# A change to a kernel

A Trainium2 kernel in raw Bass. Each change is traced through the code before it is run; then its result is given, and at the end why.

## The inputs

From the reference program:

~~~python
kernel_name = 'mk_gnn_resnorm_d4_gnn_r64_5678f9'
~~~

The reference program's inputs, by name, type and shape:

~~~text
x: float32 [100000, 64]
src: int32 [50000]
dst: int32 [50000]
edge_weight: float32 [50000]
edge_weight_n2: float32 [50000]
L0_gnn_W1_l: float32 [64, 64]
L0_gnn_b1: float32 [64]
L0_gnn_W1_r: float32 [64, 64]
L0_gnn_W2_l: float32 [64, 64]
L0_gnn_b2: float32 [64]
L0_gnn_W2_r: float32 [64, 64]
L1_gnn_W: float32 [64, 64]
L1_gnn_b: float32 [64]
L1_gnn_deg_coeff: float32 [2]
L1_gnn_coeff_param: float32 [3]
L1_gnn_scale_param: float32 [1]
L2_gnn_Wq: float32 [64, 64]
L2_gnn_Wk: float32 [64, 64]
L2_gnn_Wv: float32 [64, 64]
L3_gnn_W: float32 [128, 64]
L3_gnn_b: float32 [64]
~~~

## The kernel

This version passes the check below. Parts that the changes do not touch are left out, as marked.

~~~python
from contextlib import ExitStack
import concourse.bass as bass
from concourse import mybir
ALU = mybir.AluOpType
ACT = mybir.ActivationFunctionType
AX_X = mybir.AxisListType.X
F32 = mybir.dt.float32
I32 = mybir.dt.int32
P = 128
LANES = 125
D = 64
HEADS = 4
DH = D // HEADS
ROW2 = D + HEADS
G = 20
K = 16
SUB = 8
SKIP = 1 << 20
DMA = 16
def at(offset_ap):
    return bass.IndirectOffsetOnAxis(ap=offset_ap, axis=0)
class Memory:
    pass
class Phase(ExitStack):
    def __init__(self, nc, name):
        super().__init__()
        self.nc, self.name, self.sems = nc, name, []
    def sem(self, x):
        self.sems.append(self.nc.alloc_semaphore(self.name + x))
        return self.sems[-1]
    def sb(self, x, shape, dt=F32):
        return self.enter_context(self.nc.sbuf_tensor(self.name + x, shape, dt))
    def bank(self, x):
        return self.enter_context(self.nc.psum_tensor(self.name + x, [P, 512], F32))
    def block(self):
        return self.enter_context(self.nc.Block())
    def __exit__(self, *error):
        ended = super().__exit__(*error)
        if error[0] is None:
            self.nc.clear_and_free_semaphores(self.sems)
            self.nc.all_engine_barrier()
        return ended
def need(engine, sem, value):
    if not isinstance(value, int) or value > 0:
        engine.wait_ge(sem, value)
def rounds(engine, count, stages):
    last = max(lag for _, lag in stages)
    first = 2 + last + last % 2
    def straight(t):
        for f, lag in stages:
            if 0 <= t - lag < count:
                f(t - lag, (t - lag) % 2, (t - lag) // 2)
    assert count % 2 == 0 and count > first
    for t in range(first):
        straight(t)
    with engine.Fori(first // 2, count // 2) as i:
        for k in range(2):
            for f, lag in stages:
                f(2 * i + (k - lag), (k - lag) % 2, i + (k - lag) // 2)
    for t in range(count, count + last):
        straight(t)
def columns(dram):
    return dram.rearrange("(p t) d -> p t d", p=LANES)
def set_up(nc, m, w):
    name = "setup_"
    with Phase(nc, name) as ctx:
        sem, sb, bank = ctx.sem, ctx.sb, ctx.bank
        loaded, cleared, zeroed, zero_tile = sem("loaded"), sem("cleared"), sem("zeroed"), sem("zero_tile")
# ... lines 69 to 89 left out
        def _(sp):
            for tile, src in small:
                sp.dma_start(tile[:, :], src).then_inc(loaded, DMA)
            sp.wait_ge(cleared, 1)
            for tile, src in twice:
                sp.dma_start(tile[0:D, 0:D], src).then_inc(loaded, DMA)
                sp.dma_start(tile[D:P, D:P], src).then_inc(loaded, DMA)
            sp.dma_start(m.wqkv[0:D, 0:D], w["wq"]).then_inc(loaded, DMA)
            sp.dma_start(m.wqkv[D:P, D:2 * D], w["wk"]).then_inc(loaded, DMA)
            sp.dma_start(m.wqkv[D:P, 2 * D:3 * D], w["wv"]).then_inc(loaded, DMA)
            sp.wait_ge(zero_tile, 1)
            sums_d = m.sum_d.rearrange("(p t) d -> p (t d)", p=LANES)
            sums_s = m.sum_s.rearrange("(p t) d -> p (t d)", p=LANES)
            for i in range(16):
                sp.dma_start(sums_d[:, i * zw:(i + 1) * zw], zero[:, 0:zw]).then_inc(zeroed, DMA)
            for i in range(16):
                sp.dma_start(sums_s[:, i * zw2:(i + 1) * zw2], zero[:, 0:zw2]).then_inc(zeroed, DMA)
            sp.wait_ge(zeroed, 32 * DMA)
            sp.wait_ge(loaded, DMA * (len(small) + 2 * len(twice) + 3))
        @block.gpsimd
        def _(pool):
            for tile, _ in twice:
                pool.memset(tile[:, :], 0.0)
            pool.memset(m.wqkv[:, :], 0.0).then_inc(cleared, 1)
            pool.memset(m.ones[:, :], 1.0)
            pool.memset(zero[:, :], 0.0).then_inc(zero_tile, 1)
        @block.scalar
        def _(act):
            act.wait_ge(vec_step, 2)
            act.activation(cexp[:, :], cexp[:, :], ACT.Exp).then_inc(act_done, 1)
            act.activation(sca[:, 0:1], scp[:, :], ACT.Abs).then_inc(act_done, 1)
            act.wait_ge(act_done, 2)
            act.activation(sca[:, 1:2], sca[:, 0:1], ACT.Exp, scale=-1.0).then_inc(act_done, 1)
            act.wait_ge(act_done, 3)
            act.activation(sca[:, 2:3], sca[:, 1:2], ACT.Ln, bias=1.0).then_inc(act_done, 1)
        @block.vector
        def _(vec):
            vec.wait_ge(loaded, DMA * (len(small) + 2 * len(twice) + 3))
            vec.tensor_reduce(cmax[:, :], coef[:, :], AX_X, ALU.max).then_inc(vec_step, 1)
            vec.wait_ge(vec_step, 1)
            vec.tensor_scalar(cexp[:, :], coef[:, :], cmax[:, 0:1], None, ALU.subtract).then_inc(vec_step, 1)
            vec.wait_ge(act_done, 1)
            vec.tensor_reduce(csum[:, :], cexp[:, :], AX_X, ALU.add).then_inc(vec_step, 1)
            vec.wait_ge(vec_step, 3)
            vec.reciprocal(csum[:, :], csum[:, :]).then_inc(vec_step, 1)
            vec.wait_ge(act_done, 4)
            vec.scalar_tensor_tensor(out=scp[:, :], in0=scp[:, :], scalar=0.0, in1=sca[:, 2:3],
                                     op0=ALU.max, op1=ALU.add).then_inc(vec_step, 1)
            vec.wait_ge(vec_step, 5)
            vec.tensor_scalar(m.mix[:, :], cexp[:, :], csum[:, 0:1], scp[:, 0:1], ALU.mult, ALU.mult)
def sort_edges(nc, m, name, key_in, other_in, weights, key_out, other_out, base_out):
    E = key_in.shape[0]
# ... lines 142 to 144 left out
    W = n // P
    LW = W.bit_length() - 1
    LN_ = n.bit_length() - 1
    blocks = W // P
    full, rest = E // W, E % W
    with Phase(nc, name) as ctx:
        sem, sb, bank = ctx.sem, ctx.sb, ctx.bank
        loaded, prepared, act_done, vec_step = sem("loaded"), sem("prepared"), sem("act_done"), sem("vec_step")
# ... lines 153 to 160 left out
        ps = [ctx.enter_context(nc.psum_tensor(f"{name}ps{i}", [P, W], F32)) for i in range(3)]
# ... lines 162 to 175 left out
        def halves(ap, stride):
            v = ap.rearrange("p (a two r) -> p a two r", two=2, r=stride)
            return v[:, :, 0, :], v[:, :, 1, :]
        def halves2(ap, stride):
            v = ap.rearrange("p l (a two r) -> p l a two r", two=2, r=stride)
            return v, None
# ... lines 182 to 184 left out
        def _(sp):
            sp.wait_ge(padded, 2 + len(floats))
            for tile, src in ints + floats:
                sp.dma_start(tile[0:full, :], src[0:full * W].rearrange("(p c) -> p c", p=full)).then_inc(loaded, DMA)
                if rest:
                    sp.dma_start(tile[full:full + 1, 0:rest], src[full * W:E].rearrange("(p c) -> p c", p=1)).then_inc(loaded, DMA)
            sp.wait_ge(prepared, 2)
            outs = [(ki, key_out), (oi, other_out)] + ([(wa, base_out)] if weights else [])
            for tile, dst in outs:
                sp.dma_start(dst[0:full * W].rearrange("(p c) -> p c", p=full), tile[0:full, :]).then_inc(stored, DMA)
                if rest:
                    sp.dma_start(dst[full * W:E].rearrange("(p c) -> p c", p=1), tile[full:full + 1, 0:rest]).then_inc(stored, DMA)
            sp.wait_ge(stored, DMA * len(outs) * (2 if rest else 1))
        @block.gpsimd
        def _(pool):
            pool.memset(ki[:, :], SKIP).then_inc(padded, 1)
            pool.memset(oi[:, :], 0).then_inc(padded, 1)
            for tile, _ in floats:
                pool.memset(tile[:, :], 0.0).then_inc(padded, 1)
        n_loads = (2 + len(floats)) * (2 if rest else 1)
        @block.scalar
        def _(act):
            if weights:
                act.wait_ge(vec_step, 1)
                act.activation(az[:, :], z[:, :], ACT.Abs).then_inc(act_done, 1)
                act.wait_ge(act_done, 1)
                act.activation(az[:, :], az[:, :], ACT.Exp, scale=-1.0).then_inc(act_done, 1)
                act.wait_ge(act_done, 2)
                act.activation(az[:, :], az[:, :], ACT.Ln, bias=1.0).then_inc(act_done, 1)
            act.wait_ge(prepared, 1)
            cur, swaps, turns = 0, 0, 0
            for s in steps:
                if s[0] == "swap":
                    if swaps:
                        act.wait_ge(swapped, 3 * swaps)
                    if turns:
                        act.wait_ge(copied, turns)
                    act.copy(load[1 - cur][:, :, :], load[cur][:, :, :]).then_inc(act_done, 1)
                    cur, swaps = 1 - cur, swaps + 1
                elif s[0] == "turn":
                    turns += 1
        @block.tensor
        def _(pe):
            cur, swaps, turns, flips = 0, 0, 0, 0
            pe.wait_ge(prepared, 1)
            for s in steps:
                if s[0] == "swap":
                    cur, swaps = 1 - cur, swaps + 1
                elif s[0] == "flip":
                    flips += 1
                else:
                    pe.wait_ge(swapped, 3 * swaps)
                    if turns % 2 == 0:
                        pe.wait_ge(flipped, flips)
                    if turns:
                        pe.wait_ge(copied, turns)
                    for b in range(blocks):
                        c = slice(b * P, (b + 1) * P)
                        pe.transpose(ps[0][:, c], key[cur][:, c], m.ident[:, :])
                        pe.transpose(ps[1][:, c], load[cur][:, 0, c], m.ident[:, :])
                        t = pe.transpose(ps[2][:, c], load[cur][:, 1, c], m.ident[:, :])
                    t.then_inc(turned, 1)
                    turns += 1
        @block.vector
        def _(vec):
            vec.wait_ge(loaded, DMA * n_loads)
            if weights:
                vec.tensor_scalar(z[:, :], wb[:, :], m.deg[:, 0:1], m.deg[:, 1:2], ALU.mult, ALU.add).then_inc(vec_step, 1)
                vec.wait_ge(act_done, 3)
                vec.wait_ge(vec_step, 1)
                vec.scalar_tensor_tensor(out=z[:, :], in0=z[:, :], scalar=0.0, in1=az[:, :],
                                         op0=ALU.max, op1=ALU.add).then_inc(vec_step, 1)
                vec.wait_ge(vec_step, 2)
                vec.tensor_tensor(z[:, :], z[:, :], wa[:, :], ALU.mult).then_inc(vec_step, 1)
# ... lines 259 to 268 left out
            for s in steps:
# ... lines 270 to 299 left out
                else:
# ... lines 301 to 311 left out
                    vec.wait_ge(act_done, base_act + swaps + 1)
                    vec.wait_ge(vec_step, (4 if weights else 0) + swaps + 1)
                    for l in range(2):
                        plo, phi = halves(load[cur][:, l, :], s[1])
# ... lines 316 to 323 left out
def edge_plan(nc, m, name, key_dram, columns_f, plan, fields, carry_mask, fix_idx, fix_inv):
    EC = m.ecols
    with Phase(nc, name) as ctx:
        sem, sb, bank = ctx.sem, ctx.sb, ctx.bank
        loaded, step, turned, next_set = sem("loaded"), sem("step"), sem("turned"), sem("next_set")
        ki = sb("ki", [LANES, EC], I32)
        nxt_i, nxt = sb("nxt_i", [LANES, 1], I32), sb("nxt", [LANES, 1])
        key, same, on = sb("key", [LANES, EC]), sb("same", [LANES, EC]), sb("on", [LANES, EC])
        ones, cnt, first = sb("ones", [LANES, EC]), sb("cnt", [LANES, EC]), sb("first", [LANES, EC])
        bc = sb("bc", [LANES, LANES])
        t1, t2, t3 = sb("t1", [LANES, 1]), sb("t2", [LANES, 1]), sb("t3", [LANES, 1])
# ... lines 335 to 342 left out
        def _(sp):
            sp.dma_start(ki[:, :], lanes(key_dram)).then_inc(loaded, DMA)
            for f, (src, _) in columns_f.items():
                sp.dma_start(others[f][:, :], lanes(src)).then_inc(loaded, DMA)
            sp.wait_ge(next_set, 1)
            sp.dma_start(nxt_i[0:LANES - 1, :], lanes(key_dram)[1:LANES, 0:1],
                         allow_slow_non_contiguous=True).then_inc(loaded, DMA)
        @block.vector
        def _(vec):
            count = 0
            def did(ins):
                nonlocal count
                ins.then_inc(step, 1)
                count += 1
                vec.wait_ge(step, count)
            vec.memset(nxt_i[:, :], -1).then_inc(next_set, 1)
            vec.memset(same[:, 0:1], 0.0)
            did(vec.memset(ones[:, :], 1.0))
            vec.wait_ge(loaded, DMA * (2 + len(columns_f)))
            vec.tensor_copy(nxt[:, :], nxt_i[:, :])
            did(vec.tensor_copy(key[:, :], ki[:, :]))
            vec.tensor_tensor(same[:, 1:EC], key[:, 1:EC], key[:, 0:EC - 1], ALU.is_equal)
            vec.tensor_tensor(on[:, 0:EC - 1], key[:, 1:EC], key[:, 0:EC - 1], ALU.is_equal)
            vec.tensor_tensor(on[:, EC - 1:EC], key[:, EC - 1:EC], nxt[:, :], ALU.is_equal)
            vec.tensor_scalar(first[:, :], key[:, :], key[:, 0:1], None, ALU.is_equal)
            vec.tensor_tensor(t1[:, :], key[:, 0:1], key[:, EC - 1:EC], ALU.is_equal)
            did(vec.tensor_scalar(bc[:, :], m.ones[0:LANES, 0:LANES], key[:, 0:1], None, ALU.mult))
            vec.scalar_tensor_tensor(out=field("to"), in0=by_chunk(on), scalar=float(SKIP), in1=by_chunk(key),
                                     op0=ALU.mult, op1=ALU.add)
            vec.tensor_copy(field("same"), by_chunk(same))
            for f, tile in others.items():
                vec.tensor_copy(field(f), by_chunk(tile))
            vec.tensor_tensor_scan(cnt[:, :], same[:, :], ones[:, :], 0.0, ALU.mult, ALU.add)
            did(vec.tensor_tensor(t1[:, :], t1[:, :], on[:, EC - 1:EC], ALU.mult))
            did(vec.scalar_tensor_tensor(out=t2[:, :], in0=t1[:, :], scalar=float(SKIP), in1=key[:, 0:1],
                                         op0=ALU.mult, op1=ALU.add))
            vec.tensor_copy(fix_idx[:, :], t2[:, :])
            vec.wait_ge(turned, 1)
            did(vec.scalar_tensor_tensor(out=carry_mask[:, :], in0=psb[0:LANES, 0:LANES], scalar=key[:, EC - 1:EC],
                                         in1=m.before[:, :], op0=ALU.is_equal, op1=ALU.mult))
            vec.wait_ge(turned, 2)
            did(vec.tensor_copy(t3[:, :], psc[0:LANES, 0:1]))
            did(vec.scalar_tensor_tensor(out=cnt[:, :], in0=first[:, :], scalar=t3[:, 0:1], in1=cnt[:, :],
                                         op0=ALU.mult, op1=ALU.add))
            vec.tensor_reduce(t1[:, :], first[:, :], AX_X, ALU.add)
            did(vec.reciprocal(cnt[:, :], cnt[:, :]))
            did(vec.tensor_tensor(t1[:, :], t1[:, :], t3[:, :], ALU.add))
            if fix_inv is not None:
                vec.tensor_copy(field("inv"), by_chunk(cnt))
                did(vec.reciprocal(fix_inv[:, :], t1[:, :]))
        @block.tensor
        def _(pe):
            pe.wait_ge(step, 3)
            pe.transpose(psb[0:LANES, 0:LANES], bc[:, :], m.ident[0:LANES, 0:LANES]).then_inc(turned, 1)
            pe.wait_ge(step, 6)
            pe.matmul(psc[0:LANES, 0:1], carry_mask[:, :], cnt[:, EC - 1:EC], start=True, stop=True).then_inc(turned, 1)
def edge_phase(nc, m, name, kind, tables, plan, fields, sums, carry_mask, fix_idx, fix_inv=None):
    NCH = m.ecols // G
    NI = NCH // 2
    NF = len(fields)
    NG = fields.index("to")
    NS = NF - NG - 1
    flag = lambda f: fields.index(f) - NG - 1
    W = tables[0].shape[1]
    mean, cosine, heads = kind == "mean", kind == "cosine", kind == "heads"
    width = D if mean else ROW2
    SW = ROW2 if heads else D
    GATHERED = DMA * G * NG
    SCATTERED = DMA * G
    QC = 4
    T = G // QC
    with Phase(nc, name) as ctx:
        sem, sb, bank = ctx.sem, ctx.sb, ctx.bank
# ... lines 416 to 424 left out
        fix = sb("fix", [LANES, width])
        chain = sb("chain", [LANES, 2, G, D]) if mean else out
        source = rows if mean else out
        ps_c = bank("ps_c")
        begun = sem("begun")
        if mean:
            scaled = sem("scaled")
        else:
            step, act_math = sem("step"), sem("act_math")
            turned, turned_copied, projected, proj_copied, proj_used = sem("turned"), sem("turned_copied"), sem("projected"), sem("proj_copied"), sem("proj_used")
            projection = m.wg if cosine else m.wqkv
            PW = projection.shape[1]
            prod = sb("prod", [LANES, G, D])
            turned_rows = sb("turned_rows", [P, 2, QC * LANES])
            proj = sb("proj", [LANES, 2, G, PW])
            ps_t = [bank("ps_t0"), bank("ps_t1")]
            ps_q = [bank(f"ps_q{i}") for i in range(4)]
        if cosine:
            sq_read, biased = sem("sq_read"), sem("biased")
            sq = sb("sq", [LANES, G, 2 * D])
            dot, nrm, sim, att = sb("dot", [LANES, G]), sb("nrm", [LANES, G, 2]), sb("sim", [LANES, 2, G]), sb("att", [LANES, G])
        if heads:
            att, wts = sb("att", [LANES, G * HEADS]), sb("wts", [LANES, G * HEADS])
        block = ctx.block()
        @block.gpsimd
        def _(pool):
            def gathers(c, h, u):
                need(pool, from_ready, c + 1)
                need(pool, rows_used, c - 1)
                pool.sem_inc(begun)
                for g in range(NG):
                    for j in range(G):
                        pool.indirect_dma_start(out=rows[:, h, j, g * W:(g + 1) * W], out_offset=None,
                                                in_=tables[g], in_offset=at(idx_from[:, h, g, j:j + 1])
                                                ).then_inc(gathered[h], DMA)
            def scatters(c, h, u):
                need(pool, flags_ready, c + 1)
                if mean:
                    need(pool, scaled, c + 1)
                else:
                    need(pool, scan, G * c + G + 1)
                pool.sem_inc(begun)
                for j in range(G):
                    pool.indirect_dma_start(out=sums, out_offset=at(idx_to[:, h, j:j + 1]), in_=out[:, h, j, :],
                                            in_offset=None, bounds_check=m.nodes - 1, oob_is_err=False
                                            ).then_inc(scattered[h], DMA)
            pool.memset(fix[:, :], 0.0).then_inc(fix_clear, 1)
            rounds(pool, NCH, [(gathers, 0), (scatters, 1)])
            for h in range(2):
                pool.wait_ge(scattered[h], SCATTERED * NI)
            pool.wait_ge(fix_clear, 1)
            pool.indirect_dma_start(out=fix[:, :], out_offset=None, in_=sums, in_offset=at(fix_idx[:, 0:1]),
                                    bounds_check=m.nodes - 1, oob_is_err=False).then_inc(fix_in, DMA)
            pool.wait_ge(fixed, 1)
            pool.indirect_dma_start(out=sums, out_offset=at(fix_idx[:, 0:1]), in_=fix[:, :], in_offset=None,
                                    bounds_check=m.nodes - 1, oob_is_err=False).then_inc(fix_out, DMA)
            pool.wait_ge(fix_out, DMA)
        @block.scalar
        def _(act):
            def stage_from(c, h, u):
                need(act, gathered[h], GATHERED * u)
                act.copy(idx_from[:, h, :, :], plan[:, c, 0:NG, :]).then_inc(from_ready, 1)
            def stage_flags(c, h, u):
                need(act, scattered[h], SCATTERED * u)
                act.copy(idx_to[:, h, :], plan[:, c, NG, :])
                act.copy(flags[:, h, :, :], plan[:, c, NG + 1:NF, :]).then_inc(flags_ready, 1)
            def copy_projections(c, h, q):
                for n in (2 * q, 2 * q + 1):
                    need(act, projected, 2 * T * c + n + 1)
                    if n == 0:
                        need(act, proj_used, c - 1)
                    act.copy(proj[:, h, 2 * n:2 * n + 2, :],
                             ps_q[(2 * T * h + n) % 4][0:LANES, :].rearrange("p (a b) -> p a b", a=2)[:, :, 0:PW]
                             ).then_inc(proj_copied, 1)
            def lengths(c, h, u):
                need(act, biased, c + 1)
                need(act, sq_read, c)
                act.activation(sq[:, :, :], proj[:, h, :, :], ACT.Square).then_inc(act_math, 1)
                need(act, sq_read, c + 1)
                act.activation(nrm[:, :, :], nrm[:, :, :], ACT.Sqrt).then_inc(act_math, 1)
            def projections(c, h, u):
                for q in range(T):
                    need(act, turned, T * c + q + 1)
                    need(act, projected, 2 * (T * c + q - 1))
                    act.copy(turned_rows[:, (T * h + q) % 2, :], ps_t[(T * h + q) % 2][:, 0:QC * LANES]).then_inc(turned_copied, 1)
                    if q:
                        copy_projections(c, h, q - 1)
                copy_projections(c, h, T - 1)
            def exponentials(c, h, u):
                need(act, step, 5 * c + 3)
                act.activation(wts[:, :], att[:, :], ACT.Exp).then_inc(act_math, 1)
            own = [(projections, 0), (lengths, 0)] if cosine else [(projections, 0), (exponentials, 0)] if heads else []
            rounds(act, NCH, [(stage_from, 0), (stage_flags, 0)] + own)
        @block.tensor
        def _(pe):
            def turn(c, h, q):
                need(pe, turned_copied, T * c + q - 1)
                for r in range(QC):
                    ins = pe.transpose(ps_t[(T * h + q) % 2][:, r * LANES:(r + 1) * LANES], rows[:, h, QC * q + r, :],
                                       m.ident[0:LANES, 0:LANES])
                ins.then_inc(turned, 1)
            def project(c, h, q):
                need(pe, turned_copied, T * c + q + 1)
                for n in (2 * q, 2 * q + 1):
                    need(pe, proj_copied, 2 * T * c + n - 3)
                    for r in range(2):
                        col = (n % 2) * 2 + r
                        ins = pe.matmul(ps_q[(2 * T * h + n) % 4][0:LANES, r * 256:r * 256 + PW],
                                        turned_rows[:, (T * h + q) % 2, col * LANES:(col + 1) * LANES],
                                        projection[:, :], start=True, stop=True)
                    ins.then_inc(projected, 1)
            def project_chunk(c, h, u):
                need(pe, gathered[h], GATHERED * (u + 1))
                turn(c, h, 0)
                for q in range(1, T):
                    turn(c, h, q)
                    project(c, h, q - 1)
                need(pe, turned, T * (c + 1))
                pe.nop().then_inc(rows_used, 1)
                project(c, h, T - 1)
            if not mean:
                rounds(pe, NCH, [(project_chunk, 0)])
            pe.wait_ge(scan, G * NCH + 1)
            pe.matmul(ps_c[0:LANES, 0:SW], carry_mask[:, :], chain[:, 1, G - 1, 0:SW], start=True, stop=True).then_inc(carried, 1)
        @block.vector
        def _(vec):
            STEPS = {"mean": 0, "cosine": 8, "heads": 5}[kind]
            def messages(c, h, u):
                n = 0
                def did(ins):
                    nonlocal n
                    n += 1
                    ins.then_inc(step, 1)
                    need(vec, step, STEPS * c + n)
                if cosine:
                    wr, wc = proj[:, h, :, 0:D], proj[:, h, :, D:2 * D]
                    vec.wait_ge(proj_copied, 2 * T * (c + 1))
                    both = proj[:, h, :, :].rearrange("p g (a d) -> p (g a) d", a=2)
                    vec.tensor_tensor(both, both, m.bg[:, :].unsqueeze(1).to_broadcast([LANES, 2 * G, D]), ALU.add
                                      ).then_inc(biased, 1)
                    vec.wait_ge(biased, c + 1)
                    did(vec.tensor_tensor(prod[:, :, :], wr, wc, ALU.mult))
                    vec.tensor_reduce(dot[:, :], prod[:, :, :], AX_X, ALU.add)
                    vec.wait_ge(act_math, 2 * c + 1)
                    vec.tensor_reduce(nrm[:, :, :], sq[:, :, :].rearrange("p g (a d) -> p g a d", a=2), AX_X, ALU.add).then_inc(sq_read, 1)
                    vec.wait_ge(act_math, 2 * c + 2)
                    did(vec.tensor_tensor(att[:, :], nrm[:, :, 0], nrm[:, :, 1], ALU.mult))
                    did(vec.tensor_scalar(att[:, :], att[:, :], 1e-8, None, ALU.max))
                    did(vec.reciprocal(att[:, :], att[:, :]))
                    did(vec.tensor_tensor(dot[:, :], dot[:, :], att[:, :], ALU.mult))
                    vec.tensor_scalar(sim[:, 0, :], dot[:, :], 0.0, m.mix[:, 0:1], ALU.max, ALU.mult)
                    did(vec.tensor_scalar(sim[:, 1, :], dot[:, :], 0.0, m.mix[:, 1:2], ALU.min, ALU.mult))
                    did(vec.tensor_tensor(att[:, :], sim[:, 0, :], sim[:, 1, :], ALU.add))
                    did(vec.tensor_tensor(att[:, :], att[:, :], flags[:, h, flag("base"), :], ALU.mult))
                    need(vec, scattered[h], SCATTERED * u)
                    vec.tensor_tensor(out[:, h, :, 0:D], wc, att[:, :].unsqueeze(2).to_broadcast([LANES, G, D]), ALU.mult
                                      ).then_inc(proj_used, 1)
                    vec.wait_ge(proj_used, c + 1)
                if heads:
                    vec.wait_ge(proj_copied, 2 * T * (c + 1))
                    did(vec.tensor_tensor(prod[:, :, :], proj[:, h, :, 0:D], proj[:, h, :, D:2 * D], ALU.mult))
                    did(vec.tensor_reduce(att[:, :], prod[:, :, :].rearrange("p g (a d) -> p (g a) d", a=HEADS), AX_X, ALU.add))
                    did(vec.tensor_scalar(att[:, :], att[:, :], 10.0, -10.0, ALU.min, ALU.max))
                    vec.wait_ge(act_math, c + 1)
                    need(vec, scattered[h], SCATTERED * u)
                    did(vec.tensor_copy(out[:, h, :, D:ROW2], wts[:, :].rearrange("p (g a) -> p g a", a=HEADS)))
                    did(vec.tensor_copy(prod[:, :, :].rearrange("p g (a d) -> p (g a) d", a=HEADS),
                                        wts[:, :].unsqueeze(2).to_broadcast([LANES, G * HEADS, DH])))
                    vec.tensor_tensor(out[:, h, :, 0:D], proj[:, h, :, 2 * D:3 * D], prod[:, :, :], ALU.mult).then_inc(proj_used, 1)
                    vec.wait_ge(proj_used, c + 1)
                assert n == STEPS, n
            def chunk(c, h, u):
# ... lines 597 to 599 left out
                for j in range(G):
                    prev = chain[:, 1 - h, G - 1, 0:SW] if j == 0 else chain[:, h, j - 1, 0:SW]
                    vec.wait_ge(scan, G * c + j + 1)
                    vec.scalar_tensor_tensor(out=chain[:, h, j, 0:SW], in0=prev, scalar=flags[:, h, flag("same"), j:j + 1],
                                             in1=source[:, h, j, 0:SW], op0=ALU.mult, op1=ALU.add).then_inc(scan, 1)
                if mean:
                    vec.wait_ge(scan, G * c + G + 1)
                    vec.nop().then_inc(rows_used, 1)
                    need(vec, scattered[h], SCATTERED * u)
                    vec.tensor_tensor(out[:, h, :, :], chain[:, h, :, :],
                                      flags[:, h, flag("inv"), :].unsqueeze(2).to_broadcast([LANES, G, D]), ALU.mult
                                      ).then_inc(scaled, 1)
            if not mean:
                vec.memset(out[:, 0, :, :], 0.0)
            vec.memset(chain[:, 1, :, :], 0.0).then_inc(scan, 1)
            rounds(vec, NCH, [(chunk, 0)])
            vec.wait_ge(fix_in, DMA)
            vec.wait_ge(carried, 1)
            if mean:
                vec.scalar_tensor_tensor(out=fix[:, 0:SW], in0=ps_c[0:LANES, 0:SW], scalar=fix_inv[:, 0:1], in1=fix[:, 0:SW],
                                         op0=ALU.mult, op1=ALU.add).then_inc(fixed, 1)
            else:
                vec.tensor_tensor(fix[:, 0:SW], ps_c[0:LANES, 0:SW], fix[:, 0:SW], ALU.add).then_inc(fixed, 1)
def node_phase(nc, m, name, kind, loads, weights, bias, dst):
    NCH = m.tcols // K
    relu, unit, cosine, heads, plain = (kind == k for k in ("relu", "unit", "cosine", "heads", "plain"))
    products = not heads
    S = K // SUB
    PAIRS = SUB // 2
    ow = dst.shape[1]
    LOADED = DMA * 2
    with Phase(nc, name) as ctx:
        sem, sb, bank = ctx.sem, ctx.sb, ctx.bank
        loaded, stored = [sem("loaded0"), sem("loaded1")], [sem("stored0"), sem("stored1")]
        out_ready = sem("out_ready")
        if products:
            turned, turned_copied, multiplied, evacuated = sem("turned"), sem("turned_copied"), sem("multiplied"), sem("evacuated")
            TURNED = len(weights)
            tcp = sb("tcp", [P, 2, TURNED, PAIRS, LANES])
            ps_t = [[bank(f"ps_t{b}{e}") for e in range(TURNED)] for b in range(2)]
            ps_o = [bank("ps_o0"), bank("ps_o1")]
        tin = [sb(f"in{n}", [LANES, 2, K, t.shape[1]]) for n, t in enumerate(loads)]
        out = sb("out", [LANES, 2, K, ow])
        raw = sb("raw", [LANES, 2, K, D])
        if not relu:
            raw_ready, xs_ready, var_ready, rooted = sem("raw_ready"), sem("xs_ready"), sem("var_ready"), sem("rooted")
            rstd_ready, xn_ready, step, fin = sem("rstd_ready"), sem("xn_ready"), sem("step"), sem("fin")
            xs, xn = sb("xs", [LANES, 2, K, D]), sb("xn", [LANES, 2, K, D])
            st = sb("st", [LANES, 2, K, nc.vector.BN_STATS_DIM])
            msum, mdif, var = sb("msum", [LANES, 2, K]), sb("mdif", [LANES, K]), sb("var", [LANES, 2, K])
            rstd, shift = sb("rstd", [LANES, 2, K]), sb("shift", [LANES, 2, K])
            eps = sb("eps", [LANES, 1])
        if unit:
            x_loaded = [sem("x_loaded0"), sem("x_loaded1")]
            squared, length_sq, length, unit_ready, unit_step, scaled = sem("squared"), sem("length_sq"), sem("length"), sem("unit_ready"), sem("unit_step"), sem("scaled")
            sq, ss, rlen = sb("sq", [LANES, K, D]), sb("ss", [LANES, 2, K]), sb("rlen", [LANES, 2, K])
        if heads:
            rden, rden_step, divided = sb("rden", [LANES, 2, K * HEADS]), sem("rden_step"), sem("divided")
        block = ctx.block()
        in_cols = [columns(t) for t in loads]
        out_cols = columns(dst)
        wide = lambda t, h: t[:, h, :].unsqueeze(2).to_broadcast([LANES, K, D])
        LAG = 6 if unit else 3 if relu else 4 if heads else 5
        @block.sync
        def _(sp):
            def load(c, h, u):
                if products:
                    need(sp, turned, S * (c - 1))
                if not relu and not unit:
                    need(sp, xs_ready, c - 1)
                for t, cols in zip(tin[0:2], in_cols):
                    sp.dma_start(t[:, h, :, :], cols[:, bass.ds(c * K, K), :]).then_inc(loaded[h], DMA)
            def load_x(c, h, u):
                need(sp, xs_ready, c - 1)
                sp.dma_start(tin[2][:, h, :, :], in_cols[2][:, bass.ds(c * K, K), :]).then_inc(x_loaded[h], DMA)
            def store(c, h, u):
                need(sp, out_ready, c + 1)
                sp.dma_start(out_cols[:, bass.ds(c * K, K), :], out[:, h, :, :]).then_inc(stored[h], DMA)
            rounds(sp, NCH, [(load, 0)] + ([(load_x, 2)] if unit else []) + [(store, LAG)])
            for h in range(2):
                sp.wait_ge(stored[h], DMA * (NCH // 2))
        @block.tensor
        def _(pe):
            def turn(s):
                def stage(c, h, u):
                    need(pe, loaded[h], LOADED * (u + 1))
                    need(pe, turned_copied, S * c + s - 1)
                    for e in range(TURNED):
                        for q in range(PAIRS):
                            col = SUB * s + 2 * q
                            ins = pe.transpose(ps_t[s % 2][e][:, q * LANES:(q + 1) * LANES],
                                               tin[e][:, h, col:col + 2, :].rearrange("p a d -> p (a d)"),
                                               m.ident[0:LANES, 0:LANES])
                    ins.then_inc(turned, 1)
                return stage
            def multiply(s):
                def stage(c, h, u):
                    need(pe, turned_copied, S * c + s + 1)
                    need(pe, evacuated, S * c + s - 1)
                    for q in range(PAIRS):
                        for e in range(TURNED):
                            ins = pe.matmul(ps_o[s % 2][0:LANES, q * P:(q + 1) * P], tcp[:, s % 2, e, q, :],
                                            weights[e][:, :], start=(e == 0), stop=(e == TURNED - 1))
                    ins.then_inc(multiplied, 1)
                return stage
            if products:
                rounds(pe, NCH, [(turn(0), 0), (multiply(0), 1), (turn(1), 0), (multiply(1), 1)])
        @block.scalar
        def _(act):
            def copy_turned(s):
                def stage(c, h, u):
                    need(act, turned, S * c + s + 1)
                    need(act, multiplied, S * c + s - 1)
                    for e in range(TURNED):
                        ins = act.copy(tcp[:, s % 2, e, :, :],
                                       ps_t[s % 2][e][:, 0:PAIRS * LANES].rearrange("p (a b) -> p a b", a=PAIRS))
                    ins.then_inc(turned_copied, 1)
                return stage
            def square(c, h, u):
                need(act, raw_ready, c + 1)
                need(act, length_sq, c)
                act.activation(sq[:, :, :], raw[:, h, :, :], ACT.Square).then_inc(squared, 1)
            def root_length(c, h, u):
                need(act, length_sq, c + 1)
                act.activation(ss[:, h, :], ss[:, h, :], ACT.Sqrt).then_inc(length, 1)
            def root_variance(c, h, u):
                need(act, var_ready, c + 1)
                act.activation(var[:, h, :], var[:, h, :], ACT.Sqrt, bias=eps[:, 0:1], scale=1.0 / D).then_inc(rooted, 1)
            if relu:
                rounds(act, NCH, [(copy_turned(0), 0), (copy_turned(1), 0)])
            elif unit:
                rounds(act, NCH, [(copy_turned(0), 0), (copy_turned(1), 0), (square, 2), (root_length, 2), (root_variance, 3)])
            elif plain or cosine:
                rounds(act, NCH, [(copy_turned(0), 0), (copy_turned(1), 0), (root_variance, 2)])
            else:
                rounds(act, NCH, [(root_variance, 1)])
        @block.gpsimd
        def _(pool):
            def unit_sum(c, h, u):
                need(pool, unit_ready, c + 1)
                need(pool, x_loaded[h], DMA * (u + 1))
                need(pool, var_ready, c - 1)
                need(pool, xn_ready, c - 1)
                pool.tensor_tensor(xs[:, h, :, :], raw[:, h, :, :], wide(rlen, h), ALU.mult).then_inc(scaled, 1)
                need(pool, scaled, c + 1)
                pool.tensor_tensor(xs[:, h, :, :], xs[:, h, :, :], tin[2][:, h, :, :], ALU.add).then_inc(xs_ready, 1)
            def plain_sum(c, h, u):
                need(pool, raw_ready, c + 1)
                need(pool, var_ready, c - 1)
                need(pool, xn_ready, c - 1)
                other = tin[0][:, h, :, :] if plain else tin[1][:, h, :, 0:D]
                pool.tensor_tensor(xs[:, h, :, :], raw[:, h, :, :], other, ALU.add).then_inc(xs_ready, 1)
            def divide(c, h, u):
                need(pool, raw_ready, c + 1)
                need(pool, xs_ready, c - 1)
                pool.tensor_tensor(raw[:, h, :, :].rearrange("p k (a d) -> p k a d", a=HEADS),
                                   tin[1][:, h, :, 0:D].rearrange("p k (a d) -> p k a d", a=HEADS),
                                   rden[:, h, :].rearrange("p (k a) -> p k a", a=HEADS).unsqueeze(3).to_broadcast([LANES, K, HEADS, DH]),
                                   ALU.mult).then_inc(divided, 1)
            def normalise(c, h, u):
                need(pool, rstd_ready, c + 1)
                need(pool, out_ready, c - 1)
                pool.tensor_tensor(xn[:, h, :, :], xs[:, h, :, :], wide(rstd, h), ALU.mult).then_inc(xn_ready, 1)
            if not relu:
                first = divide if heads else plain_sum
                rounds(pool, NCH, [(normalise, 4), (unit_sum, 2)] if unit else
                       [(first, 0), (normalise, 1)] if heads else [(normalise, 3), (first, 1)])
        @block.vector
        def _(vec):
            def chain(counter, per_chunk, c):
                n = 0
                def did(ins):
                    nonlocal n
                    n += 1
                    ins.then_inc(counter, 1)
                    need(vec, counter, per_chunk * c + n)
                return did
            def evacuate(c, h, u):
                if not relu:
                    need(vec, xs_ready, c - 1)
                for s in range(S):
                    need(vec, multiplied, S * c + s + 1)
                    vec.tensor_tensor(raw[:, h, SUB * s:SUB * (s + 1), :],
                                      ps_o[s % 2][0:LANES, :].rearrange("p (a d) -> p a d", d=D),
                                      bias[:, :].unsqueeze(1).to_broadcast([LANES, SUB, D]), ALU.add).then_inc(evacuated, 1)
                need(vec, evacuated, S * (c + 1))
                if unit or plain:
                    vec.nop().then_inc(raw_ready, 1)
            def leaky(c, h, u):
                need(vec, stored[h], DMA * u)
                vec.scalar_tensor_tensor(out=out[:, h, :, :], in0=raw[:, h, :, :], scalar=0.01, in1=raw[:, h, :, :],
                                         op0=ALU.mult, op1=ALU.max).then_inc(out_ready, 1)
            def add_product(c, h, u):
                vec.scalar_tensor_tensor(out=raw[:, h, :, :], in0=raw[:, h, :, :], scalar=m.mix[:, 2:3],
                                         in1=tin[0][:, h, :, :], op0=ALU.mult, op1=ALU.add).then_inc(raw_ready, 1)
            def invert_weights(c, h, u):
                need(vec, loaded[h], LOADED * (u + 1))
                need(vec, divided, c - 1)
                vec.tensor_scalar(rden[:, h, :].rearrange("p (k a) -> p k a", a=HEADS), tin[1][:, h, :, D:ROW2], 1e-8, None,
                                  ALU.add).then_inc(rden_step, 1)
                need(vec, rden_step, c + 1)
                vec.reciprocal(rden[:, h, :], rden[:, h, :]).then_inc(raw_ready, 1)
            def add_x(c, h, u):
                need(vec, divided, c + 1)
                need(vec, xn_ready, c - 1)
                vec.tensor_tensor(xs[:, h, :, :], raw[:, h, :, :], tin[0][:, h, :, :], ALU.add).then_inc(xs_ready, 1)
            def sum_squares(c, h, u):
                need(vec, squared, c + 1)
                vec.tensor_reduce(ss[:, h, :], sq[:, :, :], AX_X, ALU.add).then_inc(length_sq, 1)
            def invert_length(c, h, u):
                need(vec, length, c + 1)
                vec.tensor_scalar(rlen[:, h, :], ss[:, h, :], 1e-12, None, ALU.max).then_inc(unit_step, 1)
                need(vec, unit_step, c + 1)
                vec.reciprocal(rlen[:, h, :], rlen[:, h, :]).then_inc(unit_ready, 1)
            def statistics(c, h, u):
                did = chain(step, 4, c)
                need(vec, xs_ready, c + 1)
                for j in range(K):
                    ins = vec.bn_stats(st[:, h, j, :], xs[:, h, j, :])
                did(ins)
                vec.tensor_tensor(msum[:, h, :], st[:, h, :, 1], st[:, h, :, 4], ALU.add)
                vec.tensor_tensor(var[:, h, :], st[:, h, :, 2], st[:, h, :, 5], ALU.add)
                did(vec.tensor_tensor(mdif[:, :], st[:, h, :, 1], st[:, h, :, 4], ALU.subtract))
                did(vec.tensor_tensor(mdif[:, :], mdif[:, :], mdif[:, :], ALU.mult))
                did(vec.scalar_tensor_tensor(out=var[:, h, :], in0=mdif[:, :], scalar=D / 4.0, in1=var[:, h, :],
                                             op0=ALU.mult, op1=ALU.add))
                vec.nop().then_inc(var_ready, 1)
            def invert_deviation(c, h, u):
                need(vec, rooted, c + 1)
                need(vec, xn_ready, c - 1)
                vec.reciprocal(rstd[:, h, :], var[:, h, :]).then_inc(fin, 1)
                need(vec, fin, c + 1)
                vec.scalar_tensor_tensor(out=shift[:, h, :], in0=msum[:, h, :], scalar=-0.5, in1=rstd[:, h, :],
                                         op0=ALU.mult, op1=ALU.mult).then_inc(rstd_ready, 1)
            def shift_out(c, h, u):
                need(vec, xn_ready, c + 1)
                need(vec, rstd_ready, c + 1)
                need(vec, stored[h], DMA * u)
                vec.tensor_tensor(out[:, h, :, :], xn[:, h, :, :], wide(shift, h),
                                  ALU.add).then_inc(out_ready, 1)
            if not relu:
                vec.memset(eps[:, :], 1e-5)
            if relu:
                rounds(vec, NCH, [(evacuate, 1), (leaky, 1)])
            if unit:
                rounds(vec, NCH, [(evacuate, 1), (invert_deviation, 4), (sum_squares, 2), (invert_length, 2), (statistics, 3),
                                  (shift_out, 4)])
            if plain:
                rounds(vec, NCH, [(evacuate, 1), (invert_deviation, 3), (statistics, 2), (shift_out, 3)])
            if cosine:
                rounds(vec, NCH, [(evacuate, 1), (add_product, 1), (invert_deviation, 3), (statistics, 2), (shift_out, 3)])
            if heads:
                rounds(vec, NCH, [(add_x, 1), (statistics, 1), (invert_weights, 0), (invert_deviation, 1), (shift_out, 2)])
def gnn_kernel(nc, w, out):
    m = Memory()
    m.nodes, m.edges = w["x"].shape[0], w["src"].shape[0]
    assert m.nodes % LANES == 0 and m.edges % LANES == 0
    m.tcols, m.ecols = m.nodes // LANES, m.edges // LANES
    assert m.tcols % (2 * K) == 0 and m.ecols % (2 * G) == 0
    NCH = m.ecols // G
    with ExitStack() as ctx:
        def dram(name, shape, dt=F32):
            return nc.dram_tensor(name, shape, dt, kind="Internal").ap()
        sb = lambda x, shape, dt=F32: ctx.enter_context(nc.sbuf_tensor(x, shape, dt))
        m.sum_d, m.sum_s = dram("sum_d", (m.nodes, D)), dram("sum_s", (m.nodes, ROW2))
        h1, x1, x2, x3 = (dram(n, (m.nodes, D)) for n in ("h1", "x1", "x2", "x3"))
        s_key, s_other, s_base = dram("s_key", (m.edges,), I32), dram("s_other", (m.edges,), I32), dram("s_base", (m.edges,))
        m.ident, m.before, m.sgn = sb("ident", [P, P]), sb("before", [LANES, LANES]), sb("sgn", [P, 8])
        m.ones = sb("ones", [P, P])
        m.deg, m.mix = sb("deg", [P, 2]), sb("mix", [LANES, 3])
        m.b1, m.b2, m.bg, m.b3 = (sb(b, [LANES, D]) for b in ("b1", "b2", "bg", "b3"))
        m.w1l, m.w1r, m.w2l, m.w2r, m.wg, m.w3x, m.w3m = (
            sb(n, [P, P]) for n in ("w1l", "w1r", "w2l", "w2r", "wg", "w3x", "w3m"))
        m.wqkv = sb("wqkv", [P, 3 * D])
        by_dst, by_src = ["from", "to", "same", "inv"], ["from_a", "from_b", "to", "same", "base"]
        plan_d = sb("plan_d", [LANES, NCH, len(by_dst), G])
        plan_s = sb("plan_s", [LANES, NCH, len(by_src), G])
        mask_d, mask_s = sb("mask_d", [LANES, LANES]), sb("mask_s", [LANES, LANES])
        fix_d, fix_s = sb("fix_d", [LANES, 1], I32), sb("fix_s", [LANES, 1], I32)
        inv_d = sb("inv_d", [LANES, 1])
        set_up(nc, m, w)
        edge_plan(nc, m, "plan_dst_", w["dst"], {"from": (w["src"], I32)}, plan_d, by_dst, mask_d, fix_d, inv_d)
        sort_edges(nc, m, "sort_src_", w["src"], w["dst"], (w["edge_weight"], w["edge_weight_n2"]), s_key, s_other, s_base)
        edge_plan(nc, m, "plan_src_", s_key, {"from_a": (s_key, I32), "from_b": (s_other, I32), "base": (s_base, F32)},
                  plan_s, by_src, mask_s, fix_s, None)
        edge_phase(nc, m, "e0_", "mean", [w["x"]], plan_d, by_dst, m.sum_d, mask_d, fix_d, inv_d)
        node_phase(nc, m, "n0_", "relu", [w["x"], m.sum_d], (m.w1r, m.w1l), m.b1, h1)
        edge_phase(nc, m, "e1_", "mean", [h1], plan_d, by_dst, m.sum_d, mask_d, fix_d, inv_d)
        node_phase(nc, m, "n1_", "unit", [h1, m.sum_d, w["x"]], (m.w2r, m.w2l), m.b2, x1)
        edge_phase(nc, m, "e2_", "cosine", [x1, x1], plan_s, by_src, m.sum_s, mask_s, fix_s)
        node_phase(nc, m, "n2_", "cosine", [x1, m.sum_s], (m.wg,), m.bg, x2)
        edge_phase(nc, m, "e3_", "heads", [x2, x2], plan_s, by_src, m.sum_s, mask_s, fix_s)
        node_phase(nc, m, "n3_", "heads", [x2, m.sum_s], None, None, x3)
        edge_phase(nc, m, "e4_", "mean", [x3], plan_d, by_dst, m.sum_d, mask_d, fix_d, inv_d)
        node_phase(nc, m, "n4_", "plain", [x3, m.sum_d], (m.w3x, m.w3m), m.b3, out)
def kernel(x, src, dst, edge_weight, edge_weight_n2, L0_gnn_W1_l, L0_gnn_b1, L0_gnn_W1_r, L0_gnn_W2_l, L0_gnn_b2,
           L0_gnn_W2_r, L1_gnn_W, L1_gnn_b, L1_gnn_deg_coeff, L1_gnn_coeff_param, L1_gnn_scale_param, L2_gnn_Wq,
# ... lines 897 to 915 left out
    w = {k: nc.dram_tensor(f"in_{k}", a.shape, mybir.dt.from_np(a.dtype), kind="ExternalInput").ap()
         for k, a in arrays.items()}
    out = nc.dram_tensor("out_0", x.shape, F32, kind="ExternalOutput").ap()
# ... lines 919 to 922 left out
~~~

## The check

Each version is built for the chip and then run in the instruction-level simulator with its race detector on. The run must end, and the outputs must be finite and agree with the reference within bounds. A version can fail by a data race, a semaphore race, a deadlock, NaN or inf, wrong values, a read of memory that it has not written, or a refusal by the build. The simulator fills memory that was never written with NaN and refuses most reads of bytes that still belong to an earlier tile.

## Change 1, to the kernel above

~~~diff
--- before.py
+++ after.py
@@ -649,6 +649,8 @@
             msum, mdif, var = sb("msum", [LANES, 2, K]), sb("mdif", [LANES, K]), sb("var", [LANES, 2, K])
             rstd, shift = sb("rstd", [LANES, 2, K]), sb("shift", [LANES, 2, K])
             eps = sb("eps", [LANES, 1])
+        if cosine:
+            prod = sb("prod", [LANES, K, D])
         if unit:
             x_loaded = [sem("x_loaded0"), sem("x_loaded1")]
             squared, length_sq, length, unit_ready, unit_step, scaled = sem("squared"), sem("length_sq"), sem("length"), sem("unit_ready"), sem("unit_step"), sem("scaled")
@@ -665,8 +667,10 @@
             def load(c, h, u):
                 if products:
                     need(sp, turned, S * (c - 1))
-                if not relu and not unit:
+                if heads:
                     need(sp, xs_ready, c - 1)
+                if plain or cosine:
+                    need(sp, raw_ready, c - 1)
                 for t, cols in zip(tin[0:2], in_cols):
                     sp.dma_start(t[:, h, :, :], cols[:, bass.ds(c * K, K), :]).then_inc(loaded[h], DMA)
             def load_x(c, h, u):
@@ -728,7 +732,7 @@
             if relu:
                 rounds(act, NCH, [(copy_turned(0), 0), (copy_turned(1), 0)])
             elif unit:
-                rounds(act, NCH, [(copy_turned(0), 0), (copy_turned(1), 0), (square, 2), (root_length, 2), (root_variance, 3)])
+                rounds(act, NCH, [(root_variance, 4), (copy_turned(0), 0), (copy_turned(1), 0), (square, 2), (root_length, 2)])
             elif plain or cosine:
                 rounds(act, NCH, [(copy_turned(0), 0), (copy_turned(1), 0), (root_variance, 2)])
             else:
@@ -743,12 +747,11 @@
                 pool.tensor_tensor(xs[:, h, :, :], raw[:, h, :, :], wide(rlen, h), ALU.mult).then_inc(scaled, 1)
                 need(pool, scaled, c + 1)
                 pool.tensor_tensor(xs[:, h, :, :], xs[:, h, :, :], tin[2][:, h, :, :], ALU.add).then_inc(xs_ready, 1)
-            def plain_sum(c, h, u):
-                need(pool, raw_ready, c + 1)
-                need(pool, var_ready, c - 1)
-                need(pool, xn_ready, c - 1)
-                other = tin[0][:, h, :, :] if plain else tin[1][:, h, :, 0:D]
-                pool.tensor_tensor(xs[:, h, :, :], raw[:, h, :, :], other, ALU.add).then_inc(xs_ready, 1)
+            def first_sum(c, h, u):
+                need(pool, loaded[h], LOADED * (u + 1))
+                need(pool, xs_ready, c - 1)
+                other = bias[:, :].unsqueeze(1).to_broadcast([LANES, K, D]) if plain else tin[1][:, h, :, 0:D]
+                pool.tensor_tensor(raw[:, h, :, :], tin[0][:, h, :, :], other, ALU.add).then_inc(raw_ready, 1)
             def divide(c, h, u):
                 need(pool, raw_ready, c + 1)
                 need(pool, xs_ready, c - 1)
@@ -761,9 +764,8 @@
                 need(pool, out_ready, c - 1)
                 pool.tensor_tensor(xn[:, h, :, :], xs[:, h, :, :], wide(rstd, h), ALU.mult).then_inc(xn_ready, 1)
             if not relu:
-                first = divide if heads else plain_sum
                 rounds(pool, NCH, [(normalise, 4), (unit_sum, 2)] if unit else
-                       [(first, 0), (normalise, 1)] if heads else [(normalise, 3), (first, 1)])
+                       [(divide, 0), (normalise, 1)] if heads else [(normalise, 3), (first_sum, 0)])
         @block.vector
         def _(vec):
             def chain(counter, per_chunk, c):
@@ -775,23 +777,32 @@
                     need(vec, counter, per_chunk * c + n)
                 return did
             def evacuate(c, h, u):
-                if not relu:
+                if unit:
                     need(vec, xs_ready, c - 1)
+                if plain or cosine:
+                    need(vec, raw_ready, c + 1)
+                if cosine:
+                    need(vec, xs_ready, c)
+                if plain:
+                    need(vec, xn_ready, c - 1)
                 for s in range(S):
                     need(vec, multiplied, S * c + s + 1)
-                    vec.tensor_tensor(raw[:, h, SUB * s:SUB * (s + 1), :],
-                                      ps_o[s % 2][0:LANES, :].rearrange("p (a d) -> p a d", d=D),
-                                      bias[:, :].unsqueeze(1).to_broadcast([LANES, SUB, D]), ALU.add).then_inc(evacuated, 1)
+                    cols = slice(SUB * s, SUB * (s + 1))
+                    target = xs[:, h, cols, :] if plain else prod[:, cols, :] if cosine else raw[:, h, cols, :]
+                    other = raw[:, h, cols, :] if plain else bias[:, :].unsqueeze(1).to_broadcast([LANES, SUB, D])
+                    vec.tensor_tensor(target, ps_o[s % 2][0:LANES, :].rearrange("p (a d) -> p a d", d=D), other, ALU.add
+                                      ).then_inc(evacuated, 1)
                 need(vec, evacuated, S * (c + 1))
                 if unit or plain:
-                    vec.nop().then_inc(raw_ready, 1)
+                    vec.nop().then_inc(raw_ready if unit else xs_ready, 1)
             def leaky(c, h, u):
                 need(vec, stored[h], DMA * u)
                 vec.scalar_tensor_tensor(out=out[:, h, :, :], in0=raw[:, h, :, :], scalar=0.01, in1=raw[:, h, :, :],
                                          op0=ALU.mult, op1=ALU.max).then_inc(out_ready, 1)
             def add_product(c, h, u):
-                vec.scalar_tensor_tensor(out=raw[:, h, :, :], in0=raw[:, h, :, :], scalar=m.mix[:, 2:3],
-                                         in1=tin[0][:, h, :, :], op0=ALU.mult, op1=ALU.add).then_inc(raw_ready, 1)
+                need(vec, xn_ready, c - 1)
+                vec.scalar_tensor_tensor(out=xs[:, h, :, :], in0=prod[:, :, :], scalar=m.mix[:, 2:3],
+                                         in1=raw[:, h, :, :], op0=ALU.mult, op1=ALU.add).then_inc(xs_ready, 1)
             def invert_weights(c, h, u):
                 need(vec, loaded[h], LOADED * (u + 1))
                 need(vec, divided, c - 1)
@@ -845,9 +856,9 @@
                 rounds(vec, NCH, [(evacuate, 1), (invert_deviation, 4), (sum_squares, 2), (invert_length, 2), (statistics, 3),
                                   (shift_out, 4)])
             if plain:
-                rounds(vec, NCH, [(evacuate, 1), (invert_deviation, 3), (statistics, 2), (shift_out, 3)])
+                rounds(vec, NCH, [(invert_deviation, 3), (evacuate, 1), (statistics, 2), (shift_out, 3)])
             if cosine:
-                rounds(vec, NCH, [(evacuate, 1), (add_product, 1), (invert_deviation, 3), (statistics, 2), (shift_out, 3)])
+                rounds(vec, NCH, [(invert_deviation, 3), (evacuate, 1), (add_product, 1), (statistics, 2), (shift_out, 3)])
             if heads:
                 rounds(vec, NCH, [(add_x, 1), (statistics, 1), (invert_weights, 0), (invert_deviation, 1), (shift_out, 2)])
 def gnn_kernel(nc, w, out):
~~~

### Trace

1. Hunks in order.
- New SBUF tile `prod` [125,16,64] F32 in the cosine node phase.
- `load`: heads keeps the `xs_ready` wait; plain and cosine now wait on `raw_ready` for c-1.
- Unit ScalarE list: `root_variance` goes from lag 3, last, to lag 4, first.
- Pool: `plain_sum` (raw+other into xs) becomes `first_sum` (tin[0]+other into raw), which waits on `loaded[h]` and `xs_ready`. Its lag goes from 1 to 0.
- `evacuate`: new waits. The target is xs (plain), prod (cosine) or raw. The nop increments `xs_ready` in plain.
- `add_product`: reads prod and raw, writes xs, increments `xs_ready`, waits on `xn_ready`.
- Vector lists for plain and cosine: `invert_deviation` moves in front of `evacuate`.
- The left-out lines of `set_up`, `chunk`, `edge_plan` and `kernel` are not touched.

2. Space. `prod` takes 16*64*4 = 4096 B per partition. The cosine node has inputs 8192+8704 B and tcp 2*1*4*125*4 = 4000 B. The unit node has inputs 3*8192 B, tcp 8000 B, and sq 4096 B where cosine has prod. The other large tiles match, so cosine stays below the unit phase, which holds the same persistent tiles. The name is `n2_prod`, distinct from `e2_prod`.

3. Arithmetic.
- Cosine before: ((ps+bias)*mix2 + tin0) + tin1[0:D]. Now prod = ps+bias, raw = tin0 + tin1[0:D], xs = prod*mix2 + raw. Same sum.
- Plain before: (ps+bias)+tin0. Now raw = tin0+bias and xs = ps+raw. Same sum.
- Unit and relu still take target raw and other bias.
- Is any new operand illegal? `first_sum` on Pool has only SBUF operands (tin, `bias`, raw). Vector reads one PSUM tensor and one SBUF tensor, all starting at partition 0. No narrow write to PSUM appears.

4. Can `load` overwrite tin early? load(c) fills slot c%2, last used by c-2. `need(sp, turned, S * (c - 1))` covers PE's reads. `need(sp, raw_ready, c - 1)` covers `first_sum(c-2)`, whose increment sits on the Pool instruction that reads tin[0], and tin[1] in cosine. For c=2 the values are turned 2 and raw_ready 1: chunk 0 exactly. Pool is a new waiter on `loaded[h]`. Could load(c+2) increments meet its wait for 32*(u+1)? They are issued only after raw_ready c+1 and turned 2(c+1), so both waiters have already passed.

5. Is raw[h] safe? first_sum(c) waits on `xs_ready` at c-1, so chunk c-2 is finished.
- In plain the increment is a nop, but it follows `need(vec, evacuated, S * (c + 1))`, which waits for the instructions that read raw. That is a completion, not just an issue.
- In cosine the increment is on add_product itself, the reader of raw.
- First read: evacuate(c) waits on `raw_ready` at c+1, so the Pool write exists first. In cosine that wait also precedes add_product(c).

6. Is xs[h] safe without Pool's `var_ready` wait? The xs writer is now Vector. Statistics(c-2) runs at vector step c and waits on `step` after its last bn_stats; evacuate(c) is at step c+1. The other reader, normalise(c-2), is covered by `need(vec, xn_ready, c - 1)`, in evacuate for plain and in add_product for cosine. Statistics(c) waits on `xs_ready` at c+1. For c=0 the nop or add_product has given 1.

7. prod has one slot. evacuate(c) in cosine waits on `xs_ready` at c, which is add_product(c-1) complete, before it overwrites. Add_product(c) reads after the `evacuated` wait at the end of evacuate. At c=1: xs_ready 1, from add_product(0). Closed.

8. Does the new plain/cosine order deadlock? Take step t.
- Vector: invert_deviation(t-3) needs rooted t-2, from ScalarE step t-1.
- Pool: normalise(t-3) then needs rstd_ready t-2, from that same leading vector stage, and out_ready t-4, from vector step t-2.
- Vector: evacuate(t-1) needs xn_ready t-2 (that normalise), raw_ready t (Pool step t-1) and multiplied 2t (PE step t). Under cosine, xs_ready t-1 comes from vector step t-1, and add_product's xn_ready t-2 from Pool step t.
- PE: turn(t) needs load(t), which waits on raw_ready t-1 (Pool step t-2) and turned 2(t-1). Multiply needs turned_copied up to 2t, which ScalarE step t-1 gives, and evacuated up to 2t-2, from vector step t-1.
- Pool: first_sum(t) needs loaded chunk t and xs_ready t-1, from vector step t-1.
- ScalarE: copies(t) use turned(t) and multiplied up to 2t, both in PE step t. Root_variance(t-2) needs statistics(t-2) at vector step t, which does not need it.

Each arrow goes to an earlier step or to an earlier stage of the same step. At t=3 invert_deviation(0) needs rooted 1, given at ScalarE step 2. SP's store(t-5) needs out_ready from vector step t-2.

9. Last trips, N chunks. Pool's greatest lag is 3, so `first` is 6, as before. At t=N+2 Vector does invert_deviation(N-1), Pool normalise(N-1), Vector shift_out(N-1). At t=N evacuate(N-1) uses first_sum(N-1) from step N-1. In a middle trip, i=4 and k=0 give t=8: first_sum(8) in slot 0, u=4, waits on loaded0 for 160, five loads. Correct.

10. Unit ScalarE order. At step t root_variance(t-4) needs var_ready t-3, from vector step t-1. Could vector step t-1 need ScalarE step t?
- Its evacuate(t-2) needs PE step t-1, whose waits on turned_copied reach 2(t-1), from ScalarE step t-2.
- invert_deviation(t-5) needs root_variance(t-5), now first at ScalarE step t-1.
- sum_squares(t-3) and invert_length(t-3) need ScalarE step t-1.
- statistics(t-4) needs unit_sum(t-4) from Pool step t-2.

None reaches ScalarE step t. `first` becomes 6 there, as already required on the vector lists. The last root_variance is at t=N+3, beside invert_deviation(N-1).

11. Does the later variance root collide with var reuse? statistics(c+2) writes the slot at vector step c+5, after invert_deviation(c) at c+4, which waited on `rooted` and then `fin`. In plain and cosine the same pair is at c+4 and c+3. msum[h] is read by the shift instruction at c+3, and shift_out(c) waits on `rstd_ready` before statistics(c+2). Held.

12. Semaphore owners in each phase: `raw_ready` is Pool's alone in plain/cosine and Vector's alone in unit/heads. `xs_ready` is Vector's in plain/cosine/heads and Pool's in unit. The PSUM waits between PE, ScalarE and Vector are unchanged.

13. No fault was found. The riskiest new access is the Vector write of xs[h] beside Pool's normalise, closed by `need(vec, xn_ready, c - 1)`, with the leading `invert_deviation` keeping that wait free of a cycle. The forecast is a pass.

Verdict before the run: it passes the check (chance of passing: 93 in 100).

### Result

The version passed the check.

## Why change 1 passed

A near version failed with a data race:

~~~text
RaceCondition: Single-core race (core 0)
WRITE(n2_prod) without proper synchronization with prior op READ(n2_prod) which is DVE instruction #4198, but this WRITE is only synchronized with DVE instructions through #4197.
[cut]
~~~

From that version to this one:

~~~diff
--- before.py
+++ after.py
@@ -766,5 +766,5 @@
             if not relu:
                 rounds(pool, NCH, [(normalise, 4), (unit_sum, 2)] if unit else
-                       [(divide, 0), (normalise, 1)] if heads else [(first_sum, 0), (normalise, 3)])
+                       [(divide, 0), (normalise, 1)] if heads else [(normalise, 3), (first_sum, 0)])
         @block.vector
         def _(vec):
@@ -782,4 +782,6 @@
                 if plain or cosine:
                     need(vec, raw_ready, c + 1)
+                if cosine:
+                    need(vec, xs_ready, c)
                 if plain:
                     need(vec, xn_ready, c - 1)
@@ -855,7 +857,7 @@
                                   (shift_out, 4)])
             if plain:
-                rounds(vec, NCH, [(evacuate, 1), (invert_deviation, 3), (statistics, 2), (shift_out, 3)])
+                rounds(vec, NCH, [(invert_deviation, 3), (evacuate, 1), (statistics, 2), (shift_out, 3)])
             if cosine:
-                rounds(vec, NCH, [(evacuate, 1), (add_product, 1), (invert_deviation, 3), (statistics, 2), (shift_out, 3)])
+                rounds(vec, NCH, [(invert_deviation, 3), (evacuate, 1), (add_product, 1), (statistics, 2), (shift_out, 3)])
             if heads:
                 rounds(vec, NCH, [(add_x, 1), (statistics, 1), (invert_weights, 0), (invert_deviation, 1), (shift_out, 2)])
~~~

The weakest point is `prod` in the cosine node phase: one slot, reused by every chunk. `evacuate(c)` writes it and `add_product(c)` reads it. The added line `need(vec, xs_ready, c)` protects the reuse. The `xs_ready` increment sits on `add_product` itself, the instruction that reads `prod`, so at c=1 the wait for 1 means that read has completed.

The near version lacked this line. Its `WRITE(n2_prod)` was ordered only "through #4197", one short of the read, #4198. The message does not name the source lines, but only `add_product` reads `prod` and only `evacuate` writes it, so the pair is `add_product(c)` and a later chunk's `evacuate`. The first such pair is bare: no Vector instruction stands between `add_product(0)` at step 1 and `evacuate(1)` at step 2, because `statistics(0)` comes later in step 2. The deciding rule comes from the message: a same-engine reuse on VectorE needs a wait or an explicit drain that covers the read. The Trainium skill calls VectorE's queue strict FIFO, so harm on a chip from this write-after-read is not established.

The reordered Vector lists matter too. In the near order `add_product(2)`, at step 3, waits for `xn_ready` 1. That needs `normalise(0)`, hence `invert_deviation(0)`, which stood later in the same step. By the code this is a cycle; not run, since the race was reported. Placing `invert_deviation` first removes it.

The trace in hindsight. The forecast was right. Step 7 decided it: at c=1 `xs_ready` must be 1, given by `add_product(0)`, before `prod` is overwritten. Step 8 correctly found the other risk and its guard, `invert_deviation` placed first.

One slip, without effect: step 10 says "`first` becomes 6 there", but it was 6 already, 2+3+1 with greatest lag 3, and is 2+4+0 now. Step 13 ranked xs[h] as the riskiest access, while the near version failed on `prod`; step 7 had closed it.

The pass settles the order doubts of steps 8 and 10 for the simulator. No step rested on left-out lines.

To carry over. When a change adds a single-slot scratch tile between two stages of one engine, check that a wait or an explicit drain that covers the last reader stands before the next chunk's write. When a wait moves into an early stage, follow it through the other engines to see that its producer does not stand later in the same step.
